# A change to a kernel

A Trainium2 kernel in raw Bass. Each change is traced through the code before it is run; then its result is given, and at the end why.

## The inputs

The reference program's inputs, by name, type and shape:

~~~text
L0_attn_x: bfloat16 [2, 1024, 256]
L0_attn_W_qkv: bfloat16 [256, 768]
L0_attn_b_qkv: bfloat16 [768]
L0_attn_W_out: bfloat16 [256, 256]
L0_attn_b_out: bfloat16 [256]
L0_ffn_router_w: float32 [16, 256]
L0_ffn_expert_bias: float32 [16]
L0_ffn_gate_proj: float32 [16, 256, 224]
L0_ffn_up_proj: float32 [16, 256, 224]
L0_ffn_down_proj: float32 [16, 224, 256]
L1_attn_Wq: float32 [256, 256]
L1_attn_Wk: float32 [256, 256]
L1_attn_Wv: float32 [256, 256]
L1_attn_Wf: float32 [32, 256]
L1_attn_bf: float32 [32]
L1_attn_Wo: float32 [256, 256]
L1_ffn_w_gate: int8 [256, 1024]
L1_ffn_w_up: int8 [256, 1024]
L1_ffn_w_down: int8 [1024, 256]
L1_ffn_s_gate: float32 [1024]
L1_ffn_s_up: float32 [1024]
L1_ffn_s_down: float32 [256]
~~~

## The kernel

This version passes the check below. Parts that the changes do not touch are left out, as marked.

~~~python
from contextlib import ExitStack
import concourse.bass as bass
from concourse import mybir
ALU = mybir.AluOpType
ACT = mybir.ActivationFunctionType
F32 = mybir.dt.float32
BF16 = mybir.dt.bfloat16
I8 = mybir.dt.int8
I32 = mybir.dt.int32
P = 128
B = 2
S = 1024
D = 256
T = B * S // P
TB = S // P
KC = D // P
EPS = 1e-5
E = 16
# ... lines 19 to 26 left out
MASKED = -1e30
class Core:
# ... lines 29 to 32 left out
    def sb(self, name, shape, dt):
        return self.ctx.enter_context(self.nc.sbuf_tensor(f"{self.tag}_{name}", shape, dt))
    def ps(self, name, shape, dt):
        return self.ctx.enter_context(self.nc.psum_tensor(f"{self.tag}_{name}", shape, dt))
    def sem(self, name):
        s = Core.semaphores.enter_context(self.nc.semaphore(f"{self.tag}_{name}"))
        Core.counted.append(s)
        return s
def clear(nc):
    with nc.Block() as block:
        @block.gpsimd
        def _(pool):
            for s in Core.counted:
# ... lines 46 to 52 stand in the diff
        block = ctx.enter_context(nc.Block())
# ... lines 54 to 61 stand in the diff
            act.dma_start(mask[:], a["mask"]).then_inc(loaded, 16)
            act.wait_ge(ident_loaded, 16)
            nc.scalar.copy(ident_b[:], ident_f[:]).then_inc(rounded, 1)
            act.wait_ge(rounded, 1)
class Norm:
# ... lines 67 to 81 left out
    def signals(self):
        self.counted, self.chain, self.std_ready, self.less_done, self.normed, self.half_set = (
            self.c.sem(n) for n in ("counted", "chain", "std_ready", "less_done", "normed", "half_set"))
# ... lines 85 to 124 left out
def normalise(nc, tag, x, xT=None, ident=None, dt=None, res=None, out=None):
    with ExitStack() as ctx:
        c = Core(nc, ctx, tag)
        added = c.sem("added")
        if res is not None:
            x_in, y, first = res
# ... lines 131 to 137 left out
        if out is not None:
            stored = c.sem("stored")
        block = ctx.enter_context(nc.Block())
        @block.gpsimd
        def _(pool):
            if res is not None:
                first.root(pool)
            if xT is not None:
                second.root(pool)
        @block.vector
        def _(dve):
            if res is not None:
# ... lines 150 to 154 left out
                for t in range(T + 1):
                    if t < T:
                        if first.rounded:
                            first.tile(dve, t, y[:, t, :], yn[:, t, :])
# ... lines 159 to 175 left out
            def _(pe):
                for g in range(T // per):
                    pe.wait_ge(second.normed, per * (g + 1))
                    if g >= 2:
                        pe.wait_ge(copied, g - 1)
                    for k in range(KC):
                        for i in range(per):
                            last = nc.tensor.transpose(turned[:, g % 2, k, i, :],
                                                       xn[:, per * g + i, k * P:(k + 1) * P], ident[:])
                    last.then_inc(turn_done, 1)
        @block.scalar
        def _(act):
            if res is not None and not first.rounded:
                for t in range(T):
                    first.tile_on_act(act, t, y[:, t, :], yn[:, t, :])
            if xT is not None:
                for g in range(T // per):
                    act.wait_ge(turn_done, g + 1)
                    nc.scalar.copy(xT[:, :, g * per * P:(g + 1) * per * P],
                                   turned[:, g % 2].rearrange("p k i n -> p k (i n)")).then_inc(copied, 1)
                act.wait_ge(copied, T // per)
        if out is not None:
            @block.sync
            def _(sp):
                o = out.rearrange("b (t p) d -> p (b t) d", p=P)
                for g in range(NG):
# ... lines 202 to 208 stand in the diff
        w_sb = c.sb("w", [P, KC, 3 * D], BF16)
        b_sb = c.sb("b", [P, 2 * KC], BF16)
        bq = c.sb("bq", [P, 2 * KC], F32)
        bv_sb = c.sb("bv", [P, D], BF16)
        qk = c.sb("qk", [P, 2 * KC, B * S], BF16)
        raw = c.sb("raw", [P, 4, 512], BF16)
# ... lines 215 to 222 stand in the diff
            sp.dma_start(w_sb[:], w.rearrange("(k p) n -> p k n", p=P)).then_inc(loaded, 16)
            sp.dma_start(b_sb[:], b[0:2 * D].rearrange("(c p) -> p c", p=P), allow_slow_non_contiguous=True).then_inc(loaded, 16)
            sp.dma_start(bv_sb[:], bv[0:1, :].broadcast_to([P, D])).then_inc(loaded, 16)
            for ch in range(2 * KC):
                rows = (q_rows if ch < KC else k_rows)
                for s in range(B):
                    sp.wait_ge(qk_ready, 4 * ch + 2 * s + 2)
                    sp.dma_start(rows[s * D + (ch % KC) * P:s * D + (ch % KC + 1) * P, :],
                                 qk[:, ch, s * S:(s + 1) * S]).then_inc(stored, 16)
            sp.wait_ge(stored, 16 * 2 * KC * B)
        @block.tensor
        def _(pe):
            pe.wait_ge(loaded, 48)
            for ch in range(2 * KC):
                for n in range(4):
                    i = 4 * ch + n
                    if i >= 4:
                        pe.wait_ge(raw_ready, i - 3)
                    for k in range(KC):
                        last = nc.tensor.matmul(acc[:, i % 4, :], w_sb[:, k, ch * P:(ch + 1) * P],
                                                xT[:, k, n * 512:(n + 1) * 512], start=(k == 0), stop=(k == KC - 1))
                    last.then_inc(acc_ready, 1)
            for t in range(T):
                if t >= 2:
                    pe.wait_ge(vraw_ready, t - 1)
                for k in range(KC):
# ... lines 249 to 254 stand in the diff
                act.wait_ge(acc_ready, i + 1)
                if i >= 4:
                    act.wait_ge(qk_ready, i - 3)
                nc.scalar.mul(raw[:, i % 4, :], acc[:, i % 4, :], 0.25 if i // 4 < KC else 1.0).then_inc(raw_ready, 1)
            for t in range(T):
                act.wait_ge(v_acc, t + 1)
                if t >= 2:
                    act.wait_ge(v_ready, t - 1)
                nc.scalar.copy(vraw[:, t % 2, :], vacc[:, t % 2, 0:D]).then_inc(vraw_ready, 1)
        @block.vector
        def _(dve):
            dve.wait_ge(loaded, 48)
            nc.vector.tensor_scalar(bq[:, 0:KC], b_sb[:, 0:KC], 0.25, None, ALU.mult).then_inc(bias_ready, 1)
            nc.vector.tensor_copy(bq[:, KC:2 * KC], b_sb[:, KC:2 * KC]).then_inc(bias_ready, 1)
            dve.wait_ge(bias_ready, 2)
            for i in range(8 * KC):
                ch = i // 4
                dve.wait_ge(raw_ready, i + 1)
                nc.vector.tensor_scalar(qk[:, ch, (i % 4) * 512:(i % 4 + 1) * 512], raw[:, i % 4, :], bq[:, ch:ch + 1],
                                        None, ALU.add).then_inc(qk_ready, 1)
            for t in range(T):
                dve.wait_ge(vraw_ready, t + 1)
# ... lines 277 to 282 left out
RING = 4
PR = 12
AHEAD = 3
HW = 32
# ... lines 287 to 291 left out
        for qb, h in ((e // 2, e % 2), (e // 2 + TB // 2, 1 - e % 2)):
# ... lines 293 to 295 left out
CHUNKS = row_chunks()
# ... lines 297 to 300 left out
def exp_steps():
    steps = []
    for half in range(2):
        for kb in range(4 * half + 4):
            q0 = max(kb, 4 * half) * P
            for h in range(2):
                steps.append((h, kb, q0, (half + 1) * 512 - q0, kb >= 4 * half))
    return steps
# ... lines 309 to 314 stand in the diff
        for h in range(2):
            out.append((qb, h, at))
            at += (qb + 1) * P
    return out, at
# ... lines 319 to 329 stand in the diff
        turned_sb = c.sb("turned_sb", [P, 4, S], BF16)
        mx = c.sb("mx", [P, 2, NI], BF16)
        total = c.sb("total", [P, 2, NI], F32)
# ... lines 333 to 337 left out
        names = ("sc_ready", "maxed", "less_max", "exp_done", "summed", "inv_ready", "p_ready", "turn_done", "pv_done", "o_free", "v_ready", "mark")
        (sc_ready, maxed, less_max, exp_done, summed, inv_ready, p_ready, turn_done, pv_done, o_free,
         v_ready, mark) = (c.sem(n) for n in names)
        copied = (c.sem("copied_even"), c.sem("copied_odd"))
        qk_loaded = (c.sem("qk_loaded0"), c.sem("qk_loaded1"))
        block = ctx.enter_context(nc.Block())
        main = units // 2 - 1
        def rounds(eng, slot):
            with eng.Fori(0, main, 1) as r:
                slot(r, 0, False)
                slot(r, 1, False)
            slot(main, 0, False)
            slot(main, 1, True)
        def after(r, j):
            return (r, 1) if j == 0 else (r + 1, 0)
        def copy_turned(eng, copy, r, j, e):
# ... lines 354 to 356 left out
            eng.wait_ge(pv_done, 2 * NI * r + n + 1)
            copy(turned_sb[:, e % 4, 0:w], turned[:, e % 2, 0:w]).then_inc(copied[e % 2], 1)
        @block.sync
        def _(sp):
            def load(r, j):
# ... lines 362 to 368 stand in the diff
                for j in range(2):
                    sp.wait_ge(sc_ready, 2 * NI * r + NI * (j + 1))
                    load(r + 1, j)
        @block.tensor
        def _(pe):
            pe.sem_inc(turn_done, 2 * NI)
            pe.sem_inc(pv_done, 4)
            def scores(r, j, e):
                qb, h, _ = ITEMS[e]
                n = NI * j + e
                if e == 0:
                    pe.wait_ge(qk_loaded[j], 64 * (r + 1))
                pe.wait_ge(maxed, 2 * NI * r + n + 1)
# ... lines 382 to 389 stand in the diff
                n = NI * j + e
                pe.wait_ge(p_ready, 2 * NI * r + n + 1)
                pe.wait_ge(copied[e % 2], NI * r + n // 2 + 1)
                for kb in range(qb + 1):
                    last = nc.tensor.transpose(turned[:, n % 2, kb * P:(kb + 1) * P],
                                               rows[:, j, at + kb * P:at + (kb + 1) * P], ident_b[:])
                last.then_inc(turn_done, 1)
            def values(r, j, e):
                qb, h, _ = ITEMS[e]
                n = NI * j + e
                if e == 0:
                    pe.wait_ge(v_ready, 2 * r + j + 1)
# ... lines 402 to 407 left out
                last.then_inc(pv_done, 1)
            for e in range(NI):
                scores(0, 0, e)
            def slot(r, j, last):
                for e in range(NI + 4):
                    if not last and e < NI:
                        scores(*after(r, j), e)
                    if 2 <= e < NI + 2:
                        turn(r, j, e - 2)
                    if e >= 4:
                        values(r, j, e - 4)
            rounds(pe, slot)
        @block.scalar
        def _(act):
            act.sem_inc(summed, 2)
            act.sem_inc(o_free, 2)
            def exp(r, j, e):
                qb, h, at = ITEMS[e]
# ... lines 426 to 428 left out
            def total_of(r, j, e):
                qb, h, at = ITEMS[e]
# ... lines 431 to 439 left out
            def slot(r, j, last):
                for e in range(NI + 2):
                    if not last and 1 <= e <= NI:
                        total_of(*after(r, j), e - 1)
                    if e - 2 in ACT_TURNED:
                        copy_turned(act, nc.scalar.copy, r, j, e - 2)
                    if not last and e < NI:
                        exp(*after(r, j), e)
                finish(r, j)
# ... lines 449 to 455 left out
        def _(pool):
            def copy_v(r, j):
                nc.gpsimd.tensor_copy(v_sb[:, j], v_units[:, 2 * r + j]).then_inc(v_ready, 1)
            copy_v(0, 0)
            def slot(r, j, last):
                if not last:
                    pool.wait_ge(pv_done, 2 * NI * r + NI * j + 4)
                    pool.sem_inc(mark)
                    copy_v(*after(r, j))
            rounds(pool, slot)
        @block.vector
        def _(dve):
# ... lines 468 to 470 left out
            def maximum(r, j, e):
                qb, h, at = ITEMS[e]
# ... lines 473 to 481 left out
            def less(r, j, e):
                qb, h, at = ITEMS[e]
# ... lines 484 to 493 left out
            def scale(r, j, e):
                qb, h, at = ITEMS[e]
# ... lines 496 to 500 left out
            def slot(r, j, last):
                for e in range(NI + 2):
# ... lines 503 to 512 left out
                        less(*after(r, j), e)
                    if e == 1:
                        inverse(r, j)
# ... lines 516 to 522 stand in the diff
        v_sb = c.sb("v", [P, RING, TB, 2, HW], dt)
        oT = c.sb("oT", [2 * HW, 2, S], F32)
        odd = c.sb("odd", [2 * HW, 2, S], F32)
        probs = c.sb("probs", [P, PR, 512], dt)
        unread = c.sb("unread", [P, SLOTS, 512], BF16)
        mx = c.sb("mx", [P, 2, 2, TB, 2], F32)
        mcol = c.sb("mcol", [P, 2, TB, 2, 64], BF16)
        row = c.ps("row", [P, SLOTS, 512], F32)
# ... lines 531 to 539 stand in the diff
        block = ctx.enter_context(nc.Block())
        main = units // RING - 1
        def rounds(eng, slot):
            with eng.Fori(0, main, 1) as g:
                for j in range(RING):
                    slot(g, j, 2)
            for j in range(RING):
                slot(main, j, min(2, RING - 1 - j))
# ... lines 548 to 550 left out
        def _(sp):
            def load(u, j):
                k_load(sp, u, k_sb[:, j], qk_loaded[j])
                q_load(sp, u, q_sb[:, j], qk_loaded[j])
            def store(u, j, g):
                sp.wait_ge(added, RING * g + j + 1)
                for h in range(2):
                    sp.dma_start(o_rows[bass.ds((u * 2 + h) * (hd + 1), hd + 1), :],
                                 oT[HW * h:HW * h + hd + 1, j % 2]).then_inc(stored[j % 2], 16)
            for k in range(2):
                sp.sem_inc(stored[k], STORED)
            for j in range(3):
                load(j, j)
            def slot(g, j, left):
                if type(g) is not int or j + 3 < RING:
                    sp.wait_ge(st_ready, NS * RING * g + NS * j + 2)
                    load(RING * g + (j + 3), (j + 3) % RING)
                store(RING * g + j, j, g)
            rounds(sp, slot)
            for k in range(2):
                sp.wait_ge(stored[k], STORED * (units // 2 + 1))
        @block.tensor
        def _(pe):
            pe.sem_inc(pv_done, PR)
            def row_chunk(g, j, i):
                qb, h, lo, w = CHUNKS[i]
                if i == 0:
                    pe.wait_ge(qk_loaded[j], 16 * loads * (g + 1))
                if i == SLOTS - 1 and (j or type(g) is not int or g):
                    pe.wait_ge(max_added, RING * g + j)
                pe.wait_ge(row_free, NC * RING * g + NC * j + i + 1)
                nc.tensor.matmul(row[:, i % SLOTS, 0:w], q_sb[:, j, qb * P:(qb + 1) * P],
                                 k_sb[:, j, h, lo:lo + w], start=True, stop=True).then_inc(row_ready, 1)
            def turn_max(g, j):
                pe.wait_ge(m_parts, 3 * RING * g + 3 * j + 3)
                pe.wait_ge(row_free, NC * RING * g + NC * (j + 1) + SLOTS)
                turned_bank = row[:, SLOTS - 1].bitcast(BF16)
                for qb in range(TB):
                    last = nc.tensor.transpose(turned_bank[:, qb * P:(qb + 1) * P],
                                               mcol[:, j % 2, qb].rearrange("p h r -> p (h r)"), ident_b[:])
                last.then_inc(turned, 1)
            def scores(g, j, s):
                h, kb, q0, w, diag = STEPS[s]
                n = NS * j + s
# ... lines 595 to 606 stand in the diff
                    pe.wait_ge(v_ready, RING * g + j + 1)
# ... lines 608 to 613 stand in the diff
                    at = HW * (2 * (kb % 2) + h)
                    last = nc.tensor.matmul(o[at:at + HW, half, q:q + w], v_sb[:, j, kb, h, :],
                                            probs[:, (NS * j + s) % PR, 0:w], start=(kb < 2), stop=(kb >= 4 * half + 2),
                                            skip_group_check=True)
                last.then_inc(pv_done, 4)
            def later(g, j, left, what):
                for i in what:
                    if i == TURN:
                        if left:
                            turn_max(*after(g, j, 1))
                    elif i >= NC // 2:
                        if left:
                            row_chunk(*after(g, j, 1), i)
                    elif left > 1:
                        row_chunk(*after(g, j, 2), i)
            for i in range(NC):
                row_chunk(0, 0, i)
            for i in range(SLOTS - 1):
                row_chunk(0, 1, i)
            turn_max(0, 0)
            for i in range(SLOTS - 1, NC // 2):
                row_chunk(0, 1, i)
            for s in range(AHEAD):
                scores(0, 0, s)
            def slot(g, j, left):
                for four in range(NS // 4):
                    for i in range(4):
                        s = 4 * four + i + AHEAD
                        if s < NS:
                            scores(g, j, s)
# ... lines 644 to 650 stand in the diff
            act.sem_inc(exp_done, AHEAD)
            act.sem_inc(o_free[0], 1)
            act.wait_ge(o_clear, 1)
            def copy_first(g, j):
                act.wait_ge(pv_done, NS * RING * g + NS * j + FIRST_HALF + PR)
                act.wait_ge(stored[j % 2], STORED * (RING // 2) * g + STORED * (j // 2 + 1))
                nc.scalar.copy(oT[:, j % 2, 0:512], o[0:2 * HW, 0, :])
                nc.scalar.copy(odd[:, j % 2, P:512], o[2 * HW:4 * HW, 0, P:512]).then_inc(o_free[0], 1)
            def copy_second(g, j):
                act.wait_ge(pv_done, NS * RING * g + NS * j + PR)
                nc.scalar.copy(oT[:, (j + 1) % 2, 512:S], o[0:2 * HW, 1])
                nc.scalar.copy(odd[:, (j + 1) % 2, 512:S], o[2 * HW:4 * HW, 1]).then_inc(o_free[1], 1)
            def slot(g, j, left):
                for s in range(NS):
                    h, kb, q0, w, _ = STEPS[s]
                    n = NS * j + s
                    act.wait_ge(st_ready, NS * RING * g + n + 1)
                    act.wait_ge(pv_done, NS * RING * g + NS * j + 4 * (s // 4 + 1))
                    nc.scalar.activation(probs[:, n % PR, 0:w], st[:, n % AHEAD, 0:w], ACT.Exp).then_inc(exp_done, 1)
                    if s == 3:
                        copy_second(g, j)
                    if s == 12:
                        copy_first(g, j)
# ... lines 674 to 676 left out
        def _(pool):
            def copy_v(u, j):
                nc.gpsimd.tensor_copy(v_sb[:, j % RING, :, :, 0:hd + 1], v_units[:, u]).then_inc(v_ready, 1)
            def add_odd(g, j):
                pool.wait_ge(o_free[1], RING * g + j + 2)
                pool.sem_inc(mark)
                to = oT[0:2 * HW, j % 2, P:S]
                nc.gpsimd.tensor_tensor(out=to, in0=to, in1=odd[:, j % 2, P:S], op=ALU.add).then_inc(added, 1)
# ... lines 685 to 697 stand in the diff
            nc.vector.memset(o[:, 1], 0.0).then_inc(o_clear, 1)
            nc.vector.memset(mcol[:], 0.0).then_inc(m_clear, 1)
            dve.wait_ge(m_clear, 1)
            def max_of(g, j, i):
                qb, h, lo, w = CHUNKS[i]
                at = S - (qb + 1) * P + lo
                dve.wait_ge(row_ready, NC * RING * g + NC * j + i + 1)
                dve.wait_ge(row_free, NC * RING * g + NC * j + i + 1)
                dve.sem_inc(mark)
                nc.vector.tensor_tensor_reduce(
                    out=unread[:, i % SLOTS, 0:w], in0=row[:, i % SLOTS, 0:w], in1=mask[:, at:at + w], scale=1.0,
                    scalar=-3e38, op0=ALU.add, op1=ALU.max,
                    accum_out=mx[:, j % 2, lo // 512, qb, h:h + 1]).then_inc(row_free, 1)
            def parts_of_max(g, j):
                m, top = mcol[:, j % 2], mx[:, j % 2, 0]
                n = 3 * RING * g + 3 * j
                dve.wait_ge(row_free, NC * RING * g + NC * (j + 1) + SLOTS)
# ... lines 715 to 717 left out
                nc.vector.tensor_scalar(m[:, :, :, m_row], top, -1.0, None, ALU.mult).then_inc(m_parts, 1)
                dve.wait_ge(m_parts, n + 2)
                nc.vector.scalar_tensor_tensor(out=m[:, :, :, m_row + 1], in0=top, scalar=-1.0,
                                               in1=m[:, :, :, m_row], op0=ALU.mult, op1=ALU.subtract).then_inc(m_parts, 1)
# ... lines 722 to 733 left out
            def slot(g, j, left):
# ... lines 735 to 747 left out
def project_out(nc, tag, att, w, bias, y, norm, ident):
    per = 4
    with ExitStack() as ctx:
# ... lines 751 to 754 left out
        raw_ready = c.sem("raw_ready")
# ... lines 756 to 758 left out
        loaded, turn_done, attT_ready, acc_ready, y_ready = (
            c.sem(n) for n in ("loaded", "turn_done", "attT_ready", "acc_ready", "y_ready"))
        block = ctx.enter_context(nc.Block())
        @block.sync
        def _(sp):
            sp.dma_start(w_sb[:], w.rearrange("(k p) n -> p k n", p=P)).then_inc(loaded, 16)
            sp.dma_start(b_sb[:], bias[0:1, :].broadcast_to([P, D])).then_inc(loaded, 16)
# ... lines 766 to 791 left out
        def _(act):
            for g in range(T // per):
                act.wait_ge(turn_done, g + 1)
                if g >= 2:
                    act.wait_ge(acc_ready, per * (g - 1))
                nc.scalar.copy(attT[:, g % 2], turned[:, g % 2]).then_inc(attT_ready, 1)
# ... lines 798 to 811 left out
def project_rows(nc, tag, o_rows, w, of_head, y, norm):
    hd = D // H1
    pieces = B * S // 512
    rows = o_rows.rearrange("(b k h r) n -> b k h r n", b=B, k=KC, r=hd + 1)
    with ExitStack() as ctx:
# ... lines 817 to 823 left out
        w_loaded, head_loaded, sums_loaded, inverted, spread, divided, acc_ready, y_ready = (c.sem(n) for n in (
            "w_loaded", "head_loaded", "sums_loaded", "inverted", "spread", "divided", "acc_ready", "y_ready"))
        loaded = [c.sem(f"loaded{n}") for n in range(pieces)]
        block = ctx.enter_context(nc.Block())
        def load(eng, n, k):
            b, lo = n // 2, n % 2 * 512
            eng.dma_start(o[:, n, k, :], rows[b, k, :, 0:hd, lo:lo + 512]).then_inc(loaded[n], 16)
        @block.sync
        def _(sp):
            sp.dma_start(sums[:], o_rows.rearrange("(h r) n -> h r n", r=hd + 1)[:, hd, :]).then_inc(sums_loaded, 16)
            for n in range(pieces):
                load(sp, n, 0)
        @block.scalar
        def _(act):
            act.dma_start(head_sb[:], of_head).then_inc(head_loaded, 16)
            for n in range(pieces):
                load(act, n, 1)
                if n == 0:
                    act.dma_start(w_sb[:], w.rearrange("(k p) n -> p k n", p=P)).then_inc(w_loaded, 16)
            for t in range(T):
                act.wait_ge(acc_ready, t + 1)
                nc.scalar.copy(y[:, t, :], acc[:, t % 2, 0:D]).then_inc(y_ready, 1)
        @block.vector
        def _(dve):
            dve.wait_ge(sums_loaded, 16)
            for half in range(2):
                at = slice(half * 512, (half + 1) * 512)
# ... lines 851 to 888 left out
def router(nc, xT, rw, bias, wts):
    with ExitStack() as ctx:
# ... lines 891 to 903 left out
        loaded, split_done, acc_ready, chain, ex_ready = (
            c.sem(n) for n in ("loaded", "split_done", "acc_ready", "chain", "ex_ready"))
        block = ctx.enter_context(nc.Block())
        @block.sync
        def _(sp):
            sp.dma_start(r_sb[:], rw.rearrange("(k p) e -> p k e", p=P)).then_inc(loaded, 16)
            sp.dma_start(b_sb[:], bias[0:1, :].broadcast_to([P, E])).then_inc(loaded, 16)
        @block.tensor
        def _(pe):
            pe.wait_ge(split_done, 4)
            for t in range(T):
                for n in range(3 * KC):
                    last = nc.tensor.matmul(acc[:, t, :], xT[:, n % KC, t * P:(t + 1) * P],
                                            parts[:, n // KC, n % KC, :], start=(n == 0), stop=(n == 3 * KC - 1))
            last.then_inc(acc_ready, 1)
        @block.scalar
        def _(act):
            act.wait_ge(chain, 3)
            nc.scalar.activation(ex[:], lm[:], ACT.Exp).then_inc(ex_ready, 1)
        @block.vector
        def _(dve):
            dve.wait_ge(loaded, 32)
            def step(i, ins):
# ... lines 927 to 952 left out
def experts(nc, xT, wts, gate, up, down, y, norm):
    with ExitStack() as ctx:
# ... lines 955 to 970 left out
        block = ctx.enter_context(nc.Block())
        main = E // 2 - 1
# ... lines 973 to 975 left out
        def rounds(eng, expert):
            with eng.Fori(0, main, 1) as r:
                expert(r, 0, False)
                expert(r, 1, False)
            expert(main, 0, False)
            expert(main, 1, True)
# ... lines 982 to 1000 left out
        def _(pool):
            def split(r, j, first):
# ... lines 1003 to 1008 left out
                def step(i, ins):
# ... lines 1010 to 1058 left out
        def _(act):
            def expert(r, j, last):
                for m in range(8):
                    n = 8 * j + m
                    act.wait_ge(gu_ready, 16 * r + n + 1)
                    act.wait_ge(act_ready, 16 * r + n + 1)
                    nc.scalar.activation(th[:, n % 2, :], gu[0:IC, n % 2, 0, :], ACT.Tanh, scale=0.5).then_inc(th_ready, 1)
            rounds(act, expert)
# ... lines 1067 to 1106 left out
def qkv1(nc, xT, wq, wk, wv, wf, bf, q_rows, k_rows, c_rows, v_units, k_sb):
    hd = D // H1
    with ExitStack() as ctx:
# ... lines 1110 to 1128 left out
        loaded, acc_ready, qf_ready, split_done, v_acc, v_out, f_acc, gates, f_chain, c_stored, set_ones = (c.sem(n) for n in names)
        stored = [c.sem("stored_a"), c.sem("stored_b")]
        block = ctx.enter_context(nc.Block())
# ... lines 1132 to 1203 left out
        def _(dve):
            def gate_step(i):
# ... lines 1206 to 1212 left out
                elif i == 1:
                    ins = nc.vector.tensor_tensor(out=zr[:], in0=za[:], in1=zr[:], op=ALU.add)
# ... lines 1215 to 1220 left out
                elif i == 3 + B:
                    ins = nc.vector.tensor_tensor(out=crest[:], in0=nsum[:], in1=cparts[:, 0], op=ALU.subtract)
                elif i == 4 + B:
                    ins = nc.vector.tensor_copy(cparts[:, 1], crest[:])
                else:
                    ins = nc.vector.tensor_tensor(out=cparts[:, 2], in0=crest[:], in1=cparts[:, 1], op=ALU.subtract)
                ins.then_inc(f_chain, 1)
            for n in range(16):
# ... lines 1229 to 1233 left out
                def step(i, ins):
# ... lines 1235 to 1243 left out
        def _(pool):
            nc.gpsimd.memset(ones[:], 1.0).then_inc(set_ones, 1)
            nc.gpsimd.memset(v_units[:, :, :, :, hd:hd + 1], 1.0).then_inc(set_ones, 1)
            nc.gpsimd.memset(k_sb[:], 0.0).then_inc(set_ones, 1)
            pool.wait_ge(set_ones, 3)
def int8_mlp(nc, xT, wg, wu, wdn, sg, su, sd, y, norm):
    with ExitStack() as ctx:
# ... lines 1251 to 1270 left out
        block = ctx.enter_context(nc.Block())
        @block.sync
        def _(sp):
            sp.dma_start(raw[:, 0], wg.rearrange("(k p) n -> p k n", p=P)).then_inc(g_loaded, 16)
            sp.dma_start(raw[:, 1], wu.rearrange("(k p) n -> p k n", p=P)).then_inc(u_loaded, 16)
            sp.dma_start(rawd[:], wdn.rearrange("(k p) n -> p k n", p=P)).then_inc(d_loaded, 16)
            sp.dma_start(s_sb[:, 0], sg.rearrange("(c p) -> p c", p=P), allow_slow_non_contiguous=True).then_inc(s_loaded, 16)
            sp.dma_start(s_sb[:, 1], su.rearrange("(c p) -> p c", p=P), allow_slow_non_contiguous=True).then_inc(s_loaded, 16)
            sp.dma_start(sd_sb[:], sd[0:1, :].broadcast_to([P, D])).then_inc(s_loaded, 16)
# ... lines 1280 to 1331 left out
        def _(pool):
            pool.wait_ge(d_loaded, 16)
            nc.gpsimd.tensor_copy(wd_sb[:], rawd[:].bitcast(I8)).then_inc(wd_ready, 1)
# ... lines 1335 to 1352 left out
        def _(dve):
# ... lines 1354 to 1383 left out
            for g in range(NG):
                for i in range(GT):
# ... lines 1386 to 1390 left out
                    nc.vector.tensor_tensor(out=y[:, n, :], in0=dn[:, n % 4, 0:D], in1=sd_sb[:], op=ALU.mult).then_inc(y_ready, 1)
                    if n:
                        dve.wait_ge(y_ready, n)
# ... lines 1394 to 1400 stand in the diff
          for n, r in (("q1_rows", B * D), ("k1_rows", B * D), ("c1_rows", B * H1))}
    data = 6 * hd
    with ExitStack() as ctx:
        c1 = Core(nc, ctx, "l1")
        v_units = c1.sb("v_units", [P, units, TB, 2, hd + 1], F32)
        k_sb = c1.sb("k", [P, RING, 2, S], BF16)
        o_rows = nc.dram_tensor("o1_rows", (B * H1 * (hd + 1), S), F32, kind="Internal").ap()
        with ExitStack() as s:
            xT = Core(nc, s, "l1").sb("xT", [P, KC, B * S], F32)
# ... lines 1410 to 1413 left out
        def part_rows(sp, u, of_head, src, sem, at, first, count, repeat=False):
            planes = src.rearrange("(a r) n -> a r n", a=3)
            for h in range(2):
                rows = planes[first:first + (1 if repeat else count), bass.ds(u * (2 * hd) + h * hd, hd), :]
                if repeat:
                    rows = rows.broadcast_to([count, hd, S])
                sp.dma_start(of_head(h)[64 * h + hd * at:64 * h + hd * (at + count), :], rows).then_inc(sem, 16)
        def q_load(sp, u, q, sem):
            part_rows(sp, u, lambda h: q, dr["q1_rows"], sem, 0, 0, 3, True)
            part_rows(sp, u, lambda h: q, dr["q1_rows"], sem, 3, 1, 2, True)
            part_rows(sp, u, lambda h: q, dr["q1_rows"], sem, 5, 2, 1)
            for h in range(2):
                sp.dma_start(q[64 * h + data:64 * (h + 1), :], a["q_tail"]).then_inc(sem, 16)
        def k_load(sp, u, k, sem):
            part_rows(sp, u, lambda h: k[:, h], dr["k1_rows"], sem, 0, 0, 3)
            part_rows(sp, u, lambda h: k[:, h], dr["k1_rows"], sem, 3, 0, 2)
            part_rows(sp, u, lambda h: k[:, h], dr["k1_rows"], sem, 5, 0, 1)
            for h in range(2):
# ... lines 1432 to 1438 stand in the diff
        c = Core(nc, ctx, "all")
        x_sb = c.sb("x", [P, T, D], BF16)
        y = c.sb("y", [P, T, D], F32)
# ... lines 1442 to 1453 stand in the diff
            hd, heads = 16, 16
            units = B * heads // 2
# ... lines 1456 to 1466 stand in the diff
        clear(nc)
        norm = Norm(nc, Core(nc, ctx, "res"), False)
        with ExitStack() as layer:
# ... lines 1470 to 1476 stand in the diff
            clear(nc)
            norm.signals()
            int8_mlp(nc, xT, a["w_gate"], a["w_up"], a["w_down"], a["s_gate"], a["s_up"], a["s_down"], y, norm)
            normalise(nc, "r3", xf, res=(xf, y, norm), out=out)
        clear(nc)
def kernel(**inputs):
    import numpy as _np
# ... lines 1484 to 1489 left out
    arrays = {
        "x": i["L0_attn_x"], "w_qkv": i["L0_attn_W_qkv"], "b_qkv": i["L0_attn_b_qkv"],
        "b_v": i["L0_attn_b_qkv"][2 * D:].reshape(1, D), "w_out": i["L0_attn_W_out"],
        "b_out": i["L0_attn_b_out"].reshape(1, D),
        "router_w": i["L0_ffn_router_w"].T, "expert_bias": i["L0_ffn_expert_bias"].reshape(1, E),
        "gate": i["L0_ffn_gate_proj"], "up": i["L0_ffn_up_proj"], "down": i["L0_ffn_down_proj"],
        "wq": i["L1_attn_Wq"].T, "wk": i["L1_attn_Wk"].T, "wv": i["L1_attn_Wv"].T, "wf": i["L1_attn_Wf"].T,
        "wo": i["L1_attn_Wo"].T, "bf": i["L1_attn_bf"].reshape(H1, 1),
        "w_gate": i["L1_ffn_w_gate"].view(_np.int32), "w_up": i["L1_ffn_w_up"].view(_np.int32),
        "w_down": i["L1_ffn_w_down"].view(_np.int32),
# ... lines 1500 to 1506 stand in the diff
        "q_tail": _np.repeat((_np.arange(16) < 3).astype(bf16)[:, None], S, axis=1),
    }
    feed, aps = {}, {}
    for name, v in arrays.items():
        v = _np.ascontiguousarray(v)
        feed[f"in_{name}"] = v
        aps[name] = nc.dram_tensor(f"in_{name}", v.shape, _mybir.dt.from_np(v.dtype), kind="ExternalInput").ap()
# ... lines 1514 to 1517 left out
~~~

## The check

Each version is built for the chip and then run in the instruction-level simulator with its race detector on. The run must end, and the outputs must be finite and agree with the reference within bounds. A version can fail by a data race, a semaphore race, a deadlock, NaN or inf, wrong values, a read of memory that it has not written, or a refusal by the build. The simulator fills memory that was never written with NaN and refuses most reads of bytes that still belong to an earlier tile.

## Change 1, to the kernel above

~~~diff
--- before.py
+++ after.py
@@ -46,7 +46,7 @@
                 pool.sem_clear(s)
     Core.counted.clear()
     Core.semaphores.close()
-def load_stage(nc, x_sb, ident_f, ident_b, mask, late, a):
+def load_stage(nc, x_sb, ident_f, ident_b, mask, a):
     with ExitStack() as ctx:
         c = Core(nc, ctx, "load")
         ident_loaded, loaded, rounded = (c.sem(n) for n in ("ident_loaded", "loaded", "rounded"))
@@ -54,8 +54,7 @@
         @block.sync
         def _(sp):
             sp.dma_start(x_sb[:], a["x"].rearrange("b (t p) d -> p (b t) d", p=P)).then_inc(loaded, 16)
-            sp.dma_start(late[:], a["late"]).then_inc(loaded, 16)
-            sp.wait_ge(loaded, 48)
+            sp.wait_ge(loaded, 32)
         @block.scalar
         def _(act):
             act.dma_start(ident_f[:], a["identity"]).then_inc(ident_loaded, 16)
@@ -202,7 +201,7 @@
                     sp.wait_ge(added, GT * (g + 1))
                     sp.dma_start(o[:, GT * g:GT * (g + 1), :], x[:, GT * g:GT * (g + 1), :]).then_inc(stored, 16)
                 sp.wait_ge(stored, 16 * NG)
-def qkv0(nc, xT, w, b, bv, q_rows, k_rows, v_units):
+def qkv0(nc, xT, w, b, bv, q_rows, k_rows, v_units, q_heads, k_heads):
     hd, heads = 16, 16
     with ExitStack() as ctx:
         c = Core(nc, ctx, "qkv0")
@@ -215,8 +214,8 @@
         vraw = c.sb("vraw", [P, 2, D], BF16)
         acc = c.ps("acc", [P, 4, 512], F32)
         vacc = c.ps("vacc", [P, 2, 512], F32)
-        names = ("loaded", "bias_ready", "acc_ready", "raw_ready", "qk_ready", "v_acc", "vraw_ready", "v_ready", "stored")
-        loaded, bias_ready, acc_ready, raw_ready, qk_ready, v_acc, vraw_ready, v_ready, stored = (c.sem(n) for n in names)
+        names = ("loaded", "bias_ready", "acc_ready", "raw_ready", "qk_ready", "v_acc", "vraw_ready", "v_ready", "stored", "rows_clear")
+        loaded, bias_ready, acc_ready, raw_ready, qk_ready, v_acc, vraw_ready, v_ready, stored, rows_clear = (c.sem(n) for n in names)
         block = ctx.enter_context(nc.Block())
         @block.sync
         def _(sp):
@@ -249,6 +248,11 @@
                     last = nc.tensor.matmul(vacc[:, t % 2, 0:D], xT[:, k, t * P:(t + 1) * P],
                                             w_sb[:, k, 2 * D:3 * D], start=(k == 0), stop=(k == KC - 1))
                 last.then_inc(v_acc, 1)
+        @block.gpsimd
+        def _(pool):
+            nc.gpsimd.memset(q_heads[:], 0.0).then_inc(rows_clear, 1)
+            nc.gpsimd.memset(k_heads[:], 0.0).then_inc(rows_clear, 1)
+            pool.wait_ge(rows_clear, 2)
         @block.scalar
         def _(act):
             for i in range(8 * KC):
@@ -309,6 +313,10 @@
 STEPS = exp_steps()
 NS = len(STEPS)
 FIRST_HALF = 8
+MASK_PAIRS = tuple(s for s in range(0, NS, 2) if STEPS[s][4])
+MASKS = len(MASK_PAIRS)
+def masks_by(step):
+    return sum(s < step for s in MASK_PAIRS)
 def items():
     out, at = [], 0
     for qb in range(TB):
@@ -319,11 +327,9 @@
 ITEMS, COLS = items()
 NI = len(ITEMS)
 ACT_TURNED = (1, 3, 5, 7, 9, 11)
-def rounded_attention(nc, units, hd, q_rows, k_rows, v_units, att, mask, ident_b):
+def rounded_attention(nc, units, hd, q_rows, k_rows, q_sb, k_sb, v_units, att, mask, ident_b):
     with ExitStack() as ctx:
         c = Core(nc, ctx, "a0")
-        q_sb = c.sb("q", [P, 2, S], BF16)
-        k_sb = c.sb("k", [P, 2, S], BF16)
         v_sb = c.sb("v", [P, 2, TB, 2 * hd], BF16)
         rows = c.sb("rows", [P, 2, COLS], BF16)
         unread = c.sb("unread", [P, 2, S], BF16)
@@ -362,7 +368,7 @@
                 for h in range(2):
                     at = (2 * r + j) * (2 * hd) + h * hd
                     sp.dma_start(q_sb[32 * h:32 * h + hd, j], q_rows[bass.ds(at, hd), :]).then_inc(qk_loaded[j], 16)
-                    sp.dma_start(k_sb[32 * h:32 * h + hd, j], k_rows[bass.ds(at, hd), :]).then_inc(qk_loaded[j], 16)
+                    sp.dma_start(k_sb[32 * h:32 * h + hd, j, h], k_rows[bass.ds(at, hd), :]).then_inc(qk_loaded[j], 16)
             load(0, 0)
             load(0, 1)
             with sp.Fori(0, main, 1) as r:
@@ -382,8 +388,8 @@
                 for lo in range(0, (qb + 1) * P, 512):
                     w = min(512, (qb + 1) * P - lo)
                     last = nc.tensor.matmul(sc[:, n % 2, lo // 512, 0:w],
-                                            q_sb[32 * h:32 * h + hd, j, qb * P:(qb + 1) * P],
-                                            k_sb[32 * h:32 * h + hd, j, lo:lo + w], start=True, stop=True)
+                                            q_sb[:, j, qb * P:(qb + 1) * P],
+                                            k_sb[:, j, h, lo:lo + w], start=True, stop=True)
                 last.then_inc(sc_ready, 1)
             def turn(r, j, e):
                 qb, h, at = ITEMS[e]
@@ -516,7 +522,7 @@
                         scale(r, j, 0)
                         scale(r, j, 1)
             rounds(dve, slot)
-def attention(nc, tag, units, hd, m_row, dt, q_load, k_load, loads, k_sb, v_units, o_rows, mask, late, ident_b):
+def attention(nc, tag, units, hd, m_row, dt, q_load, k_load, loads, k_sb, v_units, o_rows, mask, ident_b):
     with ExitStack() as ctx:
         c = Core(nc, ctx, tag)
         q_sb = c.sb("q", [P, RING, S], BF16)
@@ -531,9 +537,9 @@
         st = c.ps("st", [P, AHEAD, 512], F32)
         o = c.ps("o", [4 * HW, 2, 512], F32)
         names = ("row_ready", "row_free", "turned", "max_added", "m_parts", "m_clear", "st_ready", "exp_done",
-                 "pv_done", "v_ready", "o_clear", "added", "v_clear", "mark")
+                 "pv_done", "v_ready", "o_clear", "added", "v_clear", "masked", "mark")
         (row_ready, row_free, turned, max_added, m_parts, m_clear, st_ready, exp_done, pv_done, v_ready,
-         o_clear, added, v_clear, mark) = (c.sem(n) for n in names)
+         o_clear, added, v_clear, masked, mark) = (c.sem(n) for n in names)
         o_free = [c.sem("o_free_first"), c.sem("o_free_second")]
         stored = [c.sem("stored_a"), c.sem("stored_b")]
         qk_loaded = [c.sem(f"qk_loaded{j}") for j in range(RING)]
@@ -595,12 +601,8 @@
                 if s == 0:
                     pe.wait_ge(max_added, RING * g + j + 1)
                 pe.wait_ge(exp_done, NS * RING * g + n + 1)
-                last = nc.tensor.matmul(st[:, n % AHEAD, 0:w], k_sb[:, j, h, kb * P:(kb + 1) * P],
-                                        q_sb[:, j, q0:q0 + w], start=True, stop=True)
-                if diag:
-                    last = nc.tensor.matmul(st[:, n % AHEAD, 0:P], ident_b[:], late[:], start=False, stop=True,
-                                            skip_group_check=True)
-                last.then_inc(st_ready, 1)
+                nc.tensor.matmul(st[:, n % AHEAD, 0:w], k_sb[:, j, h, kb * P:(kb + 1) * P],
+                                 q_sb[:, j, q0:q0 + w], start=True, stop=True).then_inc(st_ready, 1)
             def values(g, j, four):
                 half = STEPS[4 * four][2] // 512
                 if four == 0:
@@ -608,6 +610,8 @@
                 if four == half * FIRST_HALF // 4:
                     pe.wait_ge(o_free[half], RING * g + j + 1)
                 pe.wait_ge(exp_done, NS * RING * g + NS * j + 4 * (four + 1) + AHEAD)
+                if STEPS[4 * four][4]:
+                    pe.wait_ge(masked, MASKS * RING * g + MASKS * j + masks_by(4 * (four + 1)))
                 for s in range(4 * four, 4 * (four + 1)):
                     h, kb, q0, w, diag = STEPS[s]
                     q = q0 - 512 * half
@@ -644,7 +648,9 @@
                         elif left:
                             scores(*after(g, j, 1), s - NS)
                         later(g, j, left, LATER[four][i])
-                    values(g, j, four)
+                        if i == 1 and four:
+                            values(g, j, four - 1)
+                values(g, j, NS // 4 - 1)
             rounds(pe, slot)
         @block.scalar
         def _(act):
@@ -685,13 +691,33 @@
             nc.gpsimd.memset(v_sb[:], 0.0).then_inc(v_clear, 1)
             pool.wait_ge(v_clear, 1)
             copy_v(0, 0)
-            def slot(g, j, left):
+            def causal(g, j, s):
+                n = NS * j + s
+                pool.wait_ge(exp_done, NS * RING * g + n + 2 + AHEAD)
+                first = probs[:, n % PR:n % PR + 2, 0:P]
+                nc.gpsimd.affine_select(first, first, [[0, 2], [1, P]], ALU.is_ge, 0.0, base=0,
+                                        channel_multiplier=-1).then_inc(masked, 1)
+            def slot(g, j, left, before):
                 if left:
                     pool.wait_ge(pv_done, NS * RING * g + NS * j + PR)
                     pool.sem_inc(mark)
                     copy_v(RING * g + j + 1, j + 1)
-                add_odd(g, j)
-            rounds(pool, slot)
+                for s in MASK_PAIRS[:MASKS // 2]:
+                    causal(g, j, s)
+                if before is not None:
+                    add_odd(*before)
+                for s in MASK_PAIRS[MASKS // 2:]:
+                    causal(g, j, s)
+            def previous(g, j):
+                return (g, j - 1) if j else (g - 1, RING - 1)
+            for j in range(RING):
+                slot(0, j, 2, previous(0, j) if j else None)
+            with pool.Fori(1, main, 1) as g:
+                for j in range(RING):
+                    slot(g, j, 2, previous(g, j))
+            for j in range(RING):
+                slot(main, j, min(2, RING - 1 - j), previous(main, j))
+            add_odd(main, RING - 1)
         @block.vector
         def _(dve):
             dve.sem_inc(row_free, SLOTS)
@@ -1394,7 +1420,7 @@
                         norm.count(n - 1, y)
             dve.wait_ge(y_ready, T)
             norm.count(T - 1, y)
-def forget_attention(nc, a, x1, xf, y, norm, ident_f, ident_b, mask, late):
+def forget_attention(nc, a, x1, xf, y, norm, ident_f, ident_b, mask):
     hd = D // H1
     units = B * H1 // 2
     dr = {n: nc.dram_tensor(n, (3 * r, S), BF16, kind="Internal").ap()
@@ -1432,7 +1458,7 @@
                 sp.dma_start(k[64 * h + data:64 * h + data + 3, h, :],
                              dr["c1_rows"].rearrange("(a r) n -> a r n", a=3)[:, bass.ds(u * 2 + h, 1), :]).then_inc(sem, 16)
                 sp.dma_start(k[64 * h + data + 3:64 * h + data + 5, h, :], a["one_rows"]).then_inc(sem, 16)
-        attention(nc, "a1", units, hd, data + 3, F32, q_load, k_load, 18, k_sb, v_units, o_rows, mask, late, ident_b)
+        attention(nc, "a1", units, hd, data + 3, F32, q_load, k_load, 18, k_sb, v_units, o_rows, mask, ident_b)
         project_rows(nc, "o1", o_rows, a["wo"], a["of_head"], y, norm)
 def program(nc, a, out):
     with ExitStack() as ctx:
@@ -1442,12 +1468,11 @@
         ident_f = c.sb("ident_f", [P, P], F32)
         ident_b = c.sb("ident_b", [P, P], BF16)
         mask = c.sb("mask", [P, S], F32)
-        late = c.sb("late", [P, P], BF16)
         xf = c.sb("xf", [P, T, D], F32)
         xT_bf = c.sb("xT_bf", [P, KC, B * S], BF16)
         q0_rows = nc.dram_tensor("q0_rows", (B * D, S), BF16, kind="Internal").ap()
         k0_rows = nc.dram_tensor("k0_rows", (B * D, S), BF16, kind="Internal").ap()
-        load_stage(nc, x_sb, ident_f, ident_b, mask, late, a)
+        load_stage(nc, x_sb, ident_f, ident_b, mask, a)
         with ExitStack() as layer:
             c0 = Core(nc, layer, "l0")
             x1 = x_sb
@@ -1456,11 +1481,13 @@
             v_units = c0.sb("v_units", [P, units, TB, 2 * hd], BF16)
             y0 = c0.sb("y0", [P, T, D], BF16)
             att = c0.sb("att", [P, TB, B * D], BF16)
+            q_heads = c0.sb("q_heads", [P, 2, S], BF16)
+            k_heads = c0.sb("k_heads", [P, 2, 2, S], BF16)
             with ExitStack() as s:
                 xT = Core(nc, s, "l0").sb("xT", [P, KC, B * S], BF16)
                 normalise(nc, "n0", x_sb, xT, ident_b, BF16)
-                qkv0(nc, xT, a["w_qkv"], a["b_qkv"], a["b_v"], q0_rows, k0_rows, v_units)
-            rounded_attention(nc, units, hd, q0_rows, k0_rows, v_units, att, mask, ident_b)
+                qkv0(nc, xT, a["w_qkv"], a["b_qkv"], a["b_v"], q0_rows, k0_rows, v_units, q_heads, k_heads)
+            rounded_attention(nc, units, hd, q0_rows, k0_rows, q_heads, k_heads, v_units, att, mask, ident_b)
             norm = Norm(nc, Core(nc, layer, "n1r"), True)
             project_out(nc, "o0", att, a["w_out"], a["b_out"], y0, norm, ident_b)
             normalise(nc, "n1", x1, xT_bf, ident_b, BF16, res=(x_sb, y0, norm))
@@ -1470,7 +1497,7 @@
             wts = Core(nc, layer, "m0").sb("wts", [P, T, E], F32)
             router(nc, xT_bf, a["router_w"], a["expert_bias"], wts)
             experts(nc, xT_bf, wts, a["gate"], a["up"], a["down"], y, norm)
-        forget_attention(nc, a, x1, xf, y, norm, ident_f, ident_b, mask, late)
+        forget_attention(nc, a, x1, xf, y, norm, ident_f, ident_b, mask)
         with ExitStack() as layer:
             xT = Core(nc, layer, "m1").sb("xT", [P, KC, B * S], F32)
             normalise(nc, "n3", xf, xT, ident_f, F32, res=(xf, y, norm))
@@ -1500,7 +1527,6 @@
         "s_gate": i["L1_ffn_s_gate"], "s_up": i["L1_ffn_s_up"], "s_down": i["L1_ffn_s_down"].reshape(1, D),
         "identity": _np.eye(P, dtype=_np.float32),
         "mask": _np.where(_np.arange(S)[None, :] - (S - P) > _np.arange(P)[:, None], _np.float32(MASKED), _np.float32(0)),
-        "late": _np.where(_np.arange(P)[None, :] < _np.arange(P)[:, None], MASKED, 0.0).astype(bf16),
         "of_head": (_np.arange(B * H1)[:, None, None, None] == _np.arange(B)[None, :, None, None] * H1
                     + (_np.arange(KC)[:, None] * P + _np.arange(P)[None, :])[None, None] // (D // H1)).astype(_np.float32),
         "one_rows": _np.ones((2, S), dtype=bf16),
~~~

### Trace

1. The diff in order.
- load_stage: drops `late` and its DMA. The sync wait goes from 48 to 32.
- qkv0: new semaphore `rows_clear`, and gpsimd memsets of `q_heads` and `k_heads`.
- Constants: `MASK_PAIRS`, `MASKS`, `masks_by`.
- rounded_attention: q and k buffers come from outside, k gains a head dimension, and score matmuls read all 128 partitions.
- attention: `late` and its second matmul go. A semaphore `masked` and gpsimd `causal` on `probs` are added. PE `values` runs one group later, and `add_odd` moves one slot later with the pool loop peeled.
- program and kernel: new allocations; `late` removed from signatures and inputs.

2. load_stage. `loaded` gets 16 from x on sync and 16 from mask on scalar. The total is 32, and `sp.wait_ge(loaded, 32)` takes the full total. ident has its own semaphore. Every printed use of `late` is gone.

3. Who writes the 128 partitions that `q_sb[:, j, ...]` and `k_sb[:, j, h, ...]` now read? The memsets cover `q_heads[:]` (4 KiB a partition) and `k_heads[:]` (8 KiB). Both increment `rows_clear`, and `pool.wait_ge(rows_clear, 2)` holds Pool until both finish inside the qkv0 block. The attention DMAs sit in a later block. They write partitions 0-15 and 32-47 of q. For k head 0 they write only 0-15 of `[.., j, 0]`, and for head 1 only 32-47 of `[.., j, 1]`. In the product for h=1, q rows 0-15 meet zeros of k, so the sum is that head's 16 rows alone. Zero rows are never overwritten with other data, since each load hits the same rows.

4. Load count and reuse: four DMAs of 16 per j give `64 * (r + 1)`. The next load waits `sc_ready` for all items of slot j, so no matmul still reads. Both matmul operands are bf16, start at partition 0, and have K=128, which is legal. Width stays at most 512 in one bank. SBUF growth is 8 KiB against the old a0 buffers and far from any limit in the printed sizes.

5. Is the mask geometry right? STEPS: half 0 has kb 0..3, giving s=0..7, all diag. Half 1 has kb 0..7, giving s=8..23, with diag from s=16. NS=24. MASK_PAIRS = 0,2,4,6,16,18,20,22 and MASKS=8. For diag steps q0 = kb*P, so columns 0:P are the diagonal block. Partition p is the key and the free index is the query. The select value is q - p with `ALU.is_ge`, so it keeps q >= p. The old `late` penalised column < row, the same set. PR=12 and n is even, so n%PR is at most 10 and `n % PR + 2` stays inside the buffer. Both steps of a pair share kb, with h 0 and 1, which the pattern `[[0, 2], [1, P]]` matches.

6. `causal` against exp. `exp_done` starts at 3. Step n+1 finished means n+2+3, exactly the wait `n + 2 + AHEAD`. For unit 0, s=0 it waits 5: exps 0 and 1 are done. For g=1, j=2, s=16: 96+48+16+5=165, meaning 162 exps, steps 0..161, with n=160 and 161. Right. The operand is SBUF, as GpSimd needs. In and out are the same AP, each core on its own partitions.

7. `causal` against PE. `masks_by(4 * (four + 1))` gives four=0: 2, four=1: 4, four=4: 6, four=5: 8. Groups 2 and 3 are unmasked and skip the wait. Unit u adds 8u. Only Pool increments `masked`, in that order, so the count names the completed selects.

8. Rewriting probs. exp of group m waits `pv_done` at 4(m+1) with 12 preset, so values of group m-3 are complete, and those waited for `masked`. The exp write is therefore ordered after both the select and the matmul reads.

9. Can the delayed `values` stall PE? In trip four, scores reach step 4four+4 before `values(four-1)`. That score needs exp 4four+1, which needs group four-3, whose values were issued two trips earlier. At i=3, score 4four+6 needs exp 4four+3, the same group. At four=0 no values run, and the previous slot ended with `values(5)`. At four=3, score 16 needs exp 13, and scalar first does `copy_first` at s=12. That wants groups 0 and 1, and `values(1)` was issued in trip 2. The loop advances. `values(2)` needs `o_free[1]` at u+1, given by `copy_second` at s=3.

10. Pool order. Slot u does copy_v(u+1), selects 0..6, add_odd(u-1), selects 16..22. add_odd(u-1) waits `o_free[1]` at u+1, from copy_second(u) at s=3, before exp 4 in scalar order. Exps 4..7 do not need add_odd. copy_first(u) needs unit u-2 stored, so added reaches u-1; add_odd(u-2) ran in slot u-1 ahead of that unit's last selects. No cycle appears. It also guards `odd` and `oT` of the same parity.

11. Peeled loop: g=0 runs as Python ints, Fori from 1 to main, then main. `previous(1, 0)` = (0, 3) waits 0+3+2=5, matching unit 3. The final `add_odd(main, RING - 1)` waits 4*main+5. The scalar lines after rounds are left out; the old last slot waited for the same value. copy_v for j=3 in the last round is skipped by left=0.

12. PSUM: `st` now gets one start=True matmul before `st_ready`, so the increment sits on the producer. st, o and row banks keep their owners. Delayed values on o bank 0 wait `o_free[0]`, and on bank 1 `o_free[1]`, so scalar reads do not meet them.

13. Does exp of unmasked future scores stay finite? The maximum comes from masked scores, so a future key can exceed it. The cumulative gate term adds up to 127 steps of minus log forget. An average above about 0.7 a step would pass exp's fp32 limit near 88. The select replaces the entry with 0.0 rather than multiplying, so an inf there would not reach the matmul. The gate data and lines are not shown, and whether an intermediate inf stops the run is not shown either. This stays open as the chief numeric risk.

14. `causal` has no `sem_inc(mark)` between wait and instruction, unlike copy_v and add_odd. `mark` has no printed wait, and scalar and PE instructions follow such waits directly. Its need is not shown; the Trainium skill does not say.

15. Weighing: no printed count, order or operand fails. The riskiest new access is the in-place select on `probs`, closed by `pool.wait_ge(exp_done, ... + n + 2 + AHEAD)` before it and the `masked` wait in `values` after it. The leftover doubt is overflow of exp above the diagonal, then the missing mark. A pass is the forecast.

Verdict before the run: it passes the check (chance of passing: 71 in 100).

### Result

The version produced NaN or inf.

~~~text
NonfiniteError: dt.float32@a1_st_set:[[1536, 128], [1, 384]]_acted has 623 nonfinite elements, 1.2674967447916665%
~~~

## Trying a fix

Step 13 found it: the 623 nonfinite elements of `a1_st`, width 384 with row step 1536, fit a `kb == 1` diagonal block, where `ACT.Exp` meets unmasked future keys. Diagonal scores need a ceiling before `Exp`; the scalar engine already owns them there.

~~~diff
--- before.py
+++ after.py
@@ -534,11 +534,12 @@
         mx = c.sb("mx", [P, 2, 2, TB, 2], F32)
         mcol = c.sb("mcol", [P, 2, TB, 2, 64], BF16)
+        room = c.sb("room", [P, 1], F32)
         row = c.ps("row", [P, SLOTS, 512], F32)
         st = c.ps("st", [P, AHEAD, 512], F32)
         o = c.ps("o", [4 * HW, 2, 512], F32)
         names = ("row_ready", "row_free", "turned", "max_added", "m_parts", "m_clear", "st_ready", "exp_done",
-                 "pv_done", "v_ready", "o_clear", "added", "v_clear", "masked", "mark")
+                 "pv_done", "v_ready", "o_clear", "added", "v_clear", "masked", "clamped", "mark")
         (row_ready, row_free, turned, max_added, m_parts, m_clear, st_ready, exp_done, pv_done, v_ready,
-         o_clear, added, v_clear, masked, mark) = (c.sem(n) for n in names)
+         o_clear, added, v_clear, masked, clamped, mark) = (c.sem(n) for n in names)
         o_free = [c.sem("o_free_first"), c.sem("o_free_second")]
         stored = [c.sem("stored_a"), c.sem("stored_b")]
@@ -657,5 +658,5 @@
             act.sem_inc(exp_done, AHEAD)
             act.sem_inc(o_free[0], 1)
-            act.wait_ge(o_clear, 1)
+            act.wait_ge(o_clear, 2)
             def copy_first(g, j):
                 act.wait_ge(pv_done, NS * RING * g + NS * j + FIRST_HALF + PR)
@@ -669,9 +670,16 @@
             def slot(g, j, left):
                 for s in range(NS):
-                    h, kb, q0, w, _ = STEPS[s]
+                    h, kb, q0, w, diag = STEPS[s]
                     n = NS * j + s
                     act.wait_ge(st_ready, NS * RING * g + n + 1)
                     act.wait_ge(pv_done, NS * RING * g + NS * j + 4 * (s // 4 + 1))
-                    nc.scalar.activation(probs[:, n % PR, 0:w], st[:, n % AHEAD, 0:w], ACT.Exp).then_inc(exp_done, 1)
+                    if diag:
+                        nc.scalar.activation(st[:, n % AHEAD, 0:w], st[:, n % AHEAD, 0:w], ACT.Relu,
+                                             bias=room[:], scale=-1.0).then_inc(clamped, 1)
+                        act.wait_ge(clamped, 2 * MASKS * RING * g + 2 * MASKS * j + sum(STEPS[i][4] for i in range(s + 1)))
+                        nc.scalar.activation(probs[:, n % PR, 0:w], st[:, n % AHEAD, 0:w], ACT.Exp,
+                                             bias=room[:], scale=-1.0).then_inc(exp_done, 1)
+                    else:
+                        nc.scalar.activation(probs[:, n % PR, 0:w], st[:, n % AHEAD, 0:w], ACT.Exp).then_inc(exp_done, 1)
                     if s == 3:
                         copy_second(g, j)
@@ -723,4 +731,5 @@
             dve.sem_inc(row_free, SLOTS)
             nc.vector.memset(o[:, 1], 0.0).then_inc(o_clear, 1)
+            nc.vector.memset(room[:], 8.0).then_inc(o_clear, 1)
             nc.vector.memset(mcol[:], 0.0).then_inc(m_clear, 1)
             dve.wait_ge(m_clear, 1)
~~~

`Relu` forms max(8 - x, 0), and `Exp` with scale -1 and bias 8 then gives exp(min(x, 8)), which is finite. Allowed scores lie near or below 0, so they keep their values, and `causal` still zeroes future keys. Each unit adds 16 to `clamped`, and `o_clear` reaches 2. A race in the moved Pool work, so far hidden by the overflow, is the main remaining risk. Chance of passing: 77 in 100.

The patched version passed the check.

The run confirms that capping diagonal scores before `Exp` cures the overflow; the patched version was not run on a chip. Width 384 fits `kb == 5` as well as the "`kb == 1` diagonal block" that the try named. Allowed scores keep their values only up to the fp32 rounding of `8 - x`, not bit for bit. The patch adds a second scalar pass over `0:w` on each diagonal step. Only `0:P` holds future keys, so a narrower `Relu` was possible, with the reversed `Exp` on `0:P` and a plain `Exp` on the rest. The value 8.0 and the `clamped` wait had no run alone.

## Why change 1 failed

The rule comes from the check's list, which names NaN or inf, and from the message: a nonfinite activation result stops the run, even where `affine_select` would overwrite it later. Before the change, the `late` matmul added MASKED to the future keys in `st` ahead of `ACT.Exp`, so the masked maximum was enough. The likely source of the excess is the forget-gate term in `c1_rows`.

On a chip the inf would also arise in `probs`. `values` waits for `masked`, so it likely never reaches a matmul. This is not run.

The trace in hindsight. Step 13 left open "whether an intermediate inf stops the run", and step 15 still ranked a pass first. The check lists "NaN or inf" as a failure of its own, beside the demand that the outputs be finite, so an intermediate inf could not be set aside. Nothing printed bounded a future score once `late` was gone. The gate values were not printed, so the size of the excess was uncertain.

Step 4 is also wrong on space. The old a0 q and k buffers took 8 KiB a partition and the new ones take 12 KiB, so growth in that stage is 4 KiB, not 8.

Step 14 noted the missing `mark`. The patched version passed without one in `causal`, so this check does not need it there.

To carry over. When a causal mask moves from before exp to after it, bound the exponent of the masked entries against the maximum actually subtracted. An inf there fails this check even if a select overwrites it before any matmul reads it.
